# A change to a kernel

A Trainium2 kernel in raw Bass. Each change is traced through the code before it is run; then its result is given, and at the end why.

## The inputs

From the reference program:

~~~python
kernel_name = 'mk_seq_preln_d1_jaxref_r4_e9fa6a'
~~~

The reference program's inputs, by name, type and shape:

~~~text
L0_attn_x: float32 [2, 2048, 256]
L0_attn_Wq: float32 [256, 256]
L0_attn_bq: float32 [256]
L0_attn_Wk: float32 [256, 256]
L0_attn_bk: float32 [256]
L0_attn_Wv: float32 [256, 256]
L0_attn_bv: float32 [256]
L0_attn_Wo: float32 [256, 256]
L0_attn_bo: float32 [256]
L0_ffn_rW1: float32 [256, 512]
L0_ffn_rb1: float32 [512]
L0_ffn_rW2: float32 [512, 4]
L0_ffn_rb2: float32 [4]
L0_ffn_We1: float32 [4, 256, 1024]
L0_ffn_be1: float32 [4, 1024]
L0_ffn_We2: float32 [4, 1024, 256]
L0_ffn_be2: float32 [4, 256]
~~~

## The kernel

This version passes the check below. Parts that the changes do not touch are left out, as marked.

~~~python
from contextlib import ExitStack
import numpy as np
import concourse.bass as bass
from concourse import mybir
F32 = mybir.dt.float32
F32R = mybir.dt.float32r
BF16 = mybir.dt.bfloat16
ALU = mybir.AluOpType
ACT = mybir.ActivationFunctionType
AXIS = mybir.AxisListType
I32 = mybir.dt.int32
U32 = mybir.dt.uint32
P = 128
BATCH, SEQ, DIM = 2, 2048, 256
HEADS = 16
HD = DIM // HEADS
TOKENS = BATCH * SEQ
TILES = TOKENS // P
BT = 4
BLOCK = BT * P
BLOCKS = TOKENS // BLOCK
BPS = SEQ // BLOCK
ST = SEQ // P
KD = DIM // P
NHEADS = BATCH * HEADS
EXPERTS, HIDDEN, RHID = 4, 1024, 512
MH = HIDDEN // P
MR = RHID // P
# ... lines 29 to 32 left out
STACK = HD * len(Q_ROWS)
SROWS = STACK + PIECES
ROW_TILES = 2
ROW_TILE = P // ROW_TILES
SPLIT = SEQ // ROW_TILES
# ... lines 38 to 44 left out
PER_TOKEN = 2
SLOTS = 512
ST_TILES = SLOTS // P
MOE_TILES = PER_TOKEN * TOKENS // SLOTS + EXPERTS - 1
REGION = TOKENS
XS_ROWS = EXPERTS * REGION + SLOTS
GATE_AT, ID_AT, ROW = DIM, DIM + EXPERTS, DIM + 8
# ... lines 52 to 57 stand in the diff
    with engine.Fori(0, pairs - 1) as i:
        body(i, False)
    body(pairs - 1, True)
def wait_apart(engine, count, sem, value, held, held_value):
# ... lines 62 to 67 left out
def load_stack(sp, dram, which, rows, stack, n, split, signal):
    for h in range(ROW_TILES):
        toks = slice(h * SPLIT, (h + 1) * SPLIT) if split else slice(0, SEQ)
# ... lines 71 to 81 left out
    def sb(name, shape, dt=F32):
        return ctx.enter_context(nc.sbuf_tensor(name, shape, dt))
    def sem(name):
        return ctx.enter_context(nc.semaphore(name))
    x_sb, v_sb, ident, max_q, max_k = (keep[n] for n in ("x", "v", "ident", "max_q0", "max_k0"))
# ... lines 87 to 96 left out
    psum = ctx.enter_context(nc.psum_tensor("psum_project", [P, 8, BLOCK], F32))
# ... lines 98 to 100 left out
    ident_in, weights_in, biases_in, pool_set = sem("ident_in"), sem("weights_in"), sem("biases_in"), sem("pool_set")
# ... lines 102 to 113 left out
    block = ctx.enter_context(nc.Block())
# ... lines 115 to 152 left out
    def _(pool):
        nc.gpsimd.memset(half[:], -0.5).then_inc(pool_set, 1)
        nc.gpsimd.memset(v_sb[:, :, 0, :], 0.0).then_inc(pool_set, 1)
        nc.gpsimd.memset(v_sb[:, :, ST + 1, :], 0.0).then_inc(pool_set, 1)
        pool.wait_ge(pool_set, 3)
        with pool.Fori(0, pairs) as i:
            for u in range(2):
                pool.wait_ge(var_ready, 2 * i + u + 1)
                nc.gpsimd.tensor_tensor(rstd[u][:], var[u][:], half[:], ALU.pow).then_inc(rstd_ready, 1)
    @block.vector
    def _(dve):
        count = dve.alloc_register("project_count")
# ... lines 165 to 228 left out
        def transposes(n, u):
            pe.wait_ge(xn_ready, n + 1)
            if not (isinstance(n, int) and n == 0):
                pe.wait_ge(xnT_ready, n)
            for k in range(KD):
                for t in range(BT):
                    last = nc.tensor.transpose(ps_t[:, k, t * P:(t + 1) * P],
                                               xn[u][:, t, k * P:(k + 1) * P], ident[:])
            last.then_inc(t_ready, 1)
# ... lines 238 to 257 left out
def attend(nc, ctx, dram, keep):
    def sb(name, shape, dt=F32):
        return ctx.enter_context(nc.sbuf_tensor(name, shape, dt))
    def sem(name):
        return ctx.enter_context(nc.semaphore(name))
    x_sb, v_sb, o_sb, ident = (keep[n] for n in ("x", "v", "o", "ident"))
# ... lines 264 to 282 left out
    psum = ctx.enter_context(nc.psum_tensor("psum_attend", [P, 8, BLOCK], F32))
# ... lines 284 to 289 left out
    CHUNKS = (0, 2, 1, 3)
# ... lines 291 to 293 left out
    def unit(n, kb, c, ends=False):
        after = (kb > HEADS_AT + 1) + (kb > SHIFT_AT + 1 and not ends)
# ... lines 296 to 305 left out
    PARTS = 2
# ... lines 307 to 310 left out
    w_stored, pads_in = keep["w_stored"], keep["pads_in"]
# ... lines 312 to 337 left out
    block = ctx.enter_context(nc.Block())
# ... lines 339 to 396 left out
        def stage(n, u):
            nc.gpsimd.tensor_copy(v_ones[u][:, :, 0:HD], v_sb[:, ds(n, 1), 1:ST + 1, :].squeeze(1)
                                  ).then_inc(v_in, 1)
        def add_bias(b):
            for vb in range(VB):
                pool.wait_ge(v_copied, VB * b + vb + 1)
                nc.gpsimd.tensor_tensor(v_tiles(b, vb), v_tiles(b, vb),
                                        bias_v[:].rearrange("p (o h d) -> p o h d", o=1, d=HD)
                                        .broadcast_to([P, 2, HEADS, HD]), ALU.add).then_inc(v_biased, 1)
# ... lines 406 to 558 left out
    def _(pe):
        count = pe.alloc_register("attend_count")
# ... lines 561 to 627 left out
        def body(i, last):
            for u in range(2):
# ... lines 630 to 632 left out
                for kb in range(ST):
# ... lines 634 to 661 left out
                    if kb == SHIFT_AT and not ends:
                        wait_bank(shift_unit(n))
                        wait_apart(pe, count, shift_ready, n + 2, ones_set, POOL_SET)
                        transpose_shift(bank_of(shift_unit(n))[0:PIECES * ST, 0:P]).then_inc(s_ready, 1)
# ... lines 666 to 672 stand in the diff
        return ctx.enter_context(nc.semaphore(name))
    x_sb, v_sb, o_sb, ident, jump = (keep[n] for n in ("x", "v", "o", "ident", "jump"))
    w_o, w_r1_hi, w_r1_lo, w_r2, b_r1 = (keep[n] for n in ("w_o", "w_r1_hi", "w_r1_lo", "w_r2", "b_r1"))
    chosen, table = keep["chosen"], keep["table"]
# ... lines 677 to 679 left out
    o_st = sb("o_st", [P, BT, DIM])
    v_st = sb("v_st", [P, BT, DIM])
    v_halo = sb("v_halo", [P, DIM])
    attnT = sb("attnT", [P, KD, BLOCK])
# ... lines 684 to 688 left out
    xT_hi, xT_lo = (sb(n, [P, KD, BLOCK], F32R) for n in ("route_xT_hi", "route_xT_lo"))
# ... lines 690 to 692 left out
    before = sb("before", [P, 2, EXPERTS, EXPERTS])
# ... lines 694 to 697 left out
    regions, full_tiles, tile_at, expert_at, tile_slots = (numbers[:, int(a):int(b)] for a, b in zip(cuts, cuts[1:]))
# ... lines 699 to 712 left out
    count = sb("count", [P, EXPERTS])
    over = sb("over", [P, EXPERTS, STEPS])
    tiles_of = sb("tiles_of", [P, EXPERTS])
    earlier = sb("earlier", [P, EXPERTS, EXPERTS])
    first_tile = sb("first_tile", [P, EXPERTS])
    reached = sb("reached", [P, MOE_TILES, EXPERTS + 1])
    shift_of = sb("shift_of", [P, EXPERTS])
    by_expert = sb("by_expert", [P, MOE_TILES, EXPERTS])
    start_of = sb("start_of", [P, MOE_TILES])
    expert_of = sb("expert_of", [P, MOE_TILES])
    psum = ctx.enter_context(nc.psum_tensor("psum_route", [P, 8, BLOCK], F32))
# ... lines 724 to 731 left out
    a_ready = [sem(f"a_ready{m}") for m in range(KD)]
    a_copied = [sem(f"a_copied{m}") for m in range(KD)]
    o_ready, residual = sem("o_ready"), sem("residual")
    stat_step, var_ready, rstd_ready = sem("stat_step"), sem("route_var"), sem("route_rstd")
    xn_ready, t_ready, hi_ready, lo_ready = (sem(n) for n in ("route_xn", "route_t", "hi_ready", "lo_ready"))
    r_ready = [sem(f"r_ready{m}") for m in range(MR)]
    rh_ready = [sem(f"rh_ready{m}") for m in range(MR)]
# ... lines 739 to 748 stand in the diff
            return dram[name].rearrange(pattern, o=1).partition_broadcast(P)
        def load_band(i):
            if i > 0:
                sp.wait_ge(a_ready[KD - 1], i)
            sp.dma_start(band[:], dram["band"][i % BPS]).then_inc(band_in, 16)
# ... lines 754 to 760 stand in the diff
                         (numbers[:], all_partitions("numbers", "(o n) -> o n")),
                         (ids[:], dram["ids"]), (counting[:], dram["counting"])):
            sp.dma_start(dst, src).then_inc(consts_in, 16)
        for i in range(1, BLOCKS):
# ... lines 765 to 773 stand in the diff
        for u in range(XROWS):
            nc.gpsimd.memset(xrow[u][:, :, ID_AT:ROW], 0.0).then_inc(half_set, 1)
        pool.wait_ge(half_set, SETS)
        def invert(i):
            pool.wait_ge(var_ready, i + 1)
            nc.gpsimd.tensor_tensor(rstd[:], var[:], half[:], ALU.pow).then_inc(rstd_ready, 1)
        def scatter(i):
            if i == 0:
                pool.wait_ge(keep["pads_in"], 16 * (NHEADS + 1))
            pool.wait_ge(slot_ready, i + 1)
            for c in range(PER_TOKEN):
                for t in range(BT):
                    at = slot_at[i % 2][:, c * BT + t:c * BT + t + 1]
                    nc.gpsimd.indirect_dma_start(dram["xs"], bass.IndirectOffsetOnAxis(ap=at, axis=0),
                                                 xrow[i % XROWS][:, t, :], None).then_inc(scattered[i % 2], 16)
        invert(0)
        for i in range(BLOCKS):
            if i + 1 < BLOCKS:
# ... lines 792 to 799 stand in the diff
            heads, kt = (i // BPS) * HEADS, (i % BPS) * BT
            if i > 0:
                act.wait_ge(a_ready[KD - 1], i)
            def tiles(src, at, n):
# ... lines 804 to 821 left out
        def exponentials(i):
            act.wait_ge(shifted, i + 1)
            nc.scalar.activation(prob[:], below_top[:], ACT.Exp).then_inc(exp_ready, 1)
        for i in range(3):
            stage(i)
# ... lines 827 to 833 stand in the diff
                                     ).then_inc(rh_ready[m], 1)
            if i + 1 < BLOCKS:
                copy_hi(i + 1)
            act.wait_ge(lg_ready, i + 1)
            nc.scalar.activation(logitsT[:], ps_r[0], ACT.Copy).then_inc(lg_copied, 1)
            if i >= 1:
                exponentials(i - 1)
# ... lines 841 to 854 stand in the diff
        def small(instruction):
            instruction.then_inc(gate_step, 1)
            done[0] += 1
            dve.wait_ge(gate_step, done[0])
        def read_logits(i):
# ... lines 860 to 866 stand in the diff
            nc.vector.tensor_tensor(below_top[:], logits[:], top[:].unsqueeze(2).broadcast_to(per_token), ALU.subtract
# ... lines 868 to 880 left out
        def weigh(i):
            dve.wait_ge(exp_ready, i + 1)
            small(nc.vector.tensor_reduce(top[:], prob[:], axis=AXIS.X, op=ALU.add))
            small(nc.vector.reciprocal(top[:], top[:]))
            small(nc.vector.tensor_tensor(prob[:], prob[:], top[:].unsqueeze(2).broadcast_to(per_token), ALU.mult))
            small(nc.vector.tensor_tensor(xrow[i % XROWS][:, :, GATE_AT:GATE_AT + EXPERTS], prob[:], mask[:],
                                          ALU.mult))
        def give_slots(i):
# ... lines 889 to 892 left out
            nc.vector.tensor_tensor(free_slot[:], ps_total, before_block, ALU.add).then_inc(place_read, 1)
            dve.wait_ge(place_read, i + 1)
            small(nc.vector.tensor_tensor(picked[:], pick[:], place[:].unsqueeze(1).broadcast_to(per_pick), ALU.mult))
            small(nc.vector.tensor_reduce(slot[:], picked[:], axis=AXIS.X, op=ALU.add))
# ... lines 897 to 927 stand in the diff
            dve.wait_ge(o_ready, i + 1)
            nc.vector.tensor_tensor(x_sb[:, tiles, :].rearrange("p t f -> p (t f)"),
                                    ps_w.rearrange("p b f -> p (b f)"),
                                    x_sb[:, tiles, :].rearrange("p t f -> p (t f)"), ALU.add).then_inc(residual, 1)
# ... lines 932 to 943 left out
            if i >= XROWS:
                dve.wait_ge(scattered[i % 2], 16 * SCATTERS * (i // 2 - 1))
            nc.vector.tensor_copy(row[:, :, ID_AT], ids[:, tiles])
            dve.wait_ge(rstd_ready, i + 1)
            for t in range(BT):
# ... lines 949 to 954 stand in the diff
            nc.vector.tensor_tensor(xT_lo[:], ps_t, xT_hi[:].bitcast(F32), ALU.subtract).then_inc(lo_ready, 1)
            if i >= 2:
                give_slots(i - 2)
            if i + 1 < BLOCKS:
# ... lines 959 to 973 stand in the diff
            pe.wait_ge(band_in, 16 * (i + 1))
            pe.wait_ge(staged, i + 1)
            if i >= 4:
                pe.wait_ge(place_read, i - 3)
# ... lines 978 to 1004 left out
        def transposes(i):
            pe.wait_ge(xn_ready, i + 1)
            if i > 0:
                pe.wait_ge(lo_ready, i)
            for k in range(KD):
                for t in range(BT):
                    last = nc.tensor.transpose(ps_t[:, k, t * P:(t + 1) * P],
                                               xrow[i % XROWS][:, t, k * P:(k + 1) * P], ident[:])
            last.then_inc(t_ready, 1)
# ... lines 1014 to 1041 left out
        def count_slots(i):
# ... lines 1043 to 1051 left out
            for t in range(BT):
# ... lines 1053 to 1058 stand in the diff
        for i in range(BLOCKS):
# ... lines 1060 to 1064 left out
            if i + 1 < BLOCKS:
                projection(i + 1)
            if i >= 1:
# ... lines 1068 to 1312 stand in the diff
            return whole.enter_context(nc.sbuf_tensor(name, shape, dt))
        def sem(name):
            return whole.enter_context(nc.semaphore(name))
# ... lines 1316 to 1323 stand in the diff
        dram["xs"] = nc.dram_tensor("xs", (XS_ROWS, ROW), F32, kind="Internal").ap()
        with ExitStack() as tokens:
            def token_sb(name, shape, dt=F32):
                return tokens.enter_context(nc.sbuf_tensor(name, shape, dt))
# ... lines 1328 to 1332 left out
            with ExitStack() as heads:
                def head_sb(name, shape, dt=F32):
                    return heads.enter_context(nc.sbuf_tensor(name, shape, dt))
# ... lines 1336 to 1340 left out
                keep["bias_v"] = head_sb("bias_v", [P, DIM])
                keep["xnT"] = keep["o"][:, 1:NHEADS + 1].rearrange("p (b k h) t d -> p b k (h t d)", b=BLOCKS, k=KD)
                for stage in (project, attend):
# ... lines 1344 to 1354 stand in the diff
    k = np.where(np.abs(d) <= WINDOW, np.exp(-d ** 2 / np.float32(2.0 * LOCAL_STRENGTH ** 2)), np.float32(0))
    k = k / (k.sum(-1, keepdims=True, dtype=np.float32) + np.float32(EPS))
    k = (np.float32(1.0 - JUMP) * k).astype(np.float32)
# ... lines 1358 to 1370 left out
def kernel(**inputs):
# ... lines 1372 to 1382 left out
    be = np.zeros((EXPERTS, P, MH + DIM), np.float32)
# ... lines 1384 to 1405 left out
    dram = {n: nc.dram_tensor(f"in_{n}", v.shape, mybir.dt.from_np(v.dtype), kind="ExternalInput").ap()
            for n, v in arrays.items()}
    dram["out"] = nc.dram_tensor("out", (TOKENS, DIM), F32, kind="ExternalOutput").ap()
# ... lines 1409 to 1411 left out
~~~

## The check

Each version is built for the chip and then run in the instruction-level simulator with its race detector on. The run must end, and the outputs must be finite and agree with the reference within bounds. A version can fail by a data race, a semaphore race, a deadlock, NaN or inf, wrong values, a read of memory that it has not written, or a refusal by the build. The simulator fills memory that was never written with NaN and refuses most reads of bytes that still belong to an earlier tile. The race detector takes semaphore waits and drains, with what follows from them, as order. Queue order serves between TensorE's matmuls and transposes, except in the row-tile case below; on another engine it does not order a compute instruction's write after an earlier compute instruction's read, whatever the distance. It also counts as data races, when nothing orders them, two engines on one PSUM bank and 32-partition quadrant, reads included; two matmuls from different row tiles of one tiling mode into one bank and quadrant; and two Pool instructions in which different Q7 cores both read or both write the same 16 partitions, the cores being counted from each operand's start partition. A wait on an engine's compute instruction covers its earlier compute instructions. Most reads of SBUF or PSUM bytes last written under another tensor's name are refused, padding included.

## Change 1, to the kernel above

~~~diff
--- before.py
+++ after.py
@@ -52,6 +52,8 @@
 CHUNK = 512
 W_CHUNKS = 2 * DIM * HIDDEN // (P * CHUNK)
 STEPS = TOKENS // SLOTS - 1
+EARLY = PER_TOKEN * SEQ // SLOTS - EXPERTS + 1
+LATE = MOE_TILES - EARLY
 def ds(start, size):
     return bass.ds(start, size)
 def twice(engine, pairs, body):
@@ -666,7 +668,7 @@
         twice(pe, pairs, body)
         pe.wait_ge(o_copied, NHEADS + 1)
         transpose_heads(ps_tr).then_inc(last_tr, 1)
-def route(nc, ctx, dram, keep, block):
+def route_and_experts(nc, ctx, dram, keep, block):
     def sb(name, shape, dt=F32):
         return ctx.enter_context(nc.sbuf_tensor(name, shape, dt))
     def sem(name):
@@ -739,10 +741,48 @@
     lg_ready, lg_copied, lg_tr, lg_read = (sem(n) for n in ("lg_ready", "lg_copied", "lg_tr", "lg_read"))
     gate_step, shifted, exp_ready, mask_ready = (sem(n) for n in ("gate_step", "shifted", "exp_ready", "mask_ready"))
     place_ready, place_read, slot_ready = sem("place_ready"), sem("place_read"), sem("slot_ready")
-    scattered, residual_out, first_weights, table_ready = (
-        keep[n] for n in ("scattered", "residual_out", "first_weights", "table_ready"))
     CONSTS, SETS = 5, 1 + XROWS
     SCATTERS = PER_TOKEN * BT
+    HALF = BLOCKS // BATCH
+    scattered = [sem(f"scattered{u}") for u in range(2)]
+    residual_out = [sem(f"residual_out{h}") for h in range(BATCH)]
+    table_ready = sem("table_ready")
+    LAG, PS_H, H, HALVES = 2, 2, 2, 4
+    TURN = 4
+    w = keep["w"]
+    x_at = x_sb[:].rearrange("p t f -> p (t f)")
+    ends = np.cumsum([0, BT * ROW, BT * ROW, SLOTS, SLOTS, MH + DIM, MH + DIM])
+    xs0, xs1, h0, h1, biases0, biases1 = (x_at[:, int(a):int(b)] for a, b in zip(ends, ends[1:]))
+    xs = [part.rearrange("p (t f) -> p t f", f=ROW) for part in (xs0, xs1)]
+    h, biases = [h0, h1], [biases0, biases1]
+    y = [x_sb[:, HALF * BT:HALF * BT + BT, :], attnT[:].rearrange("p k (a f) -> p (k a) f", f=DIM)]
+    rows = [o_st, v_st]
+    h_hi = [sb(f"h_hi{c}", [P, SLOTS], F32R)[:] for c in range(HALVES)]
+    h_lo = [sb(f"h_lo{c}", [P, SLOTS], F32R)[:] for c in range(HALVES)]
+    xT_hi0 = keep["w_end"][:, 0:KD * SLOTS].rearrange("p (k n) -> p k n", k=KD)
+    xT = [(xT_hi0, sb("xT_lo0", [P, KD, SLOTS], F32R)[:]), (xT_hi[:], xT_lo[:])]
+    gates = [sb(f"gates{u}", [P, BT, EXPERTS]) for u in range(2)]
+    gate = [sb(f"gate{u}", [P, BT]) for u in range(2)]
+    token = [sb(f"token{u}", [P, BT], U32) for u in range(2)]
+    full = sb("full", [P, EXPERTS])
+    first_full = sb("first_full", [P, EXPERTS])
+    taken = sb("taken", [P, EXPERTS])
+    ps_x = psum[:, 2:4, :]
+    ps_h = [psum[:, 4 + c, :] for c in range(PS_H)]
+    ps_y = [psum[:, 6:8, :], psum[:, 0:2, :]]
+    xs_in = [sem(f"xs_in{u}") for u in range(2)]
+    biases_in = [sem(f"biases_in{u}") for u in range(2)]
+    w1_in = [sem(f"w1_in{u}") for u in range(2)]
+    w2_in = [sem(f"w2_in{u}") for u in range(2)]
+    x_tr, x_hi, x_lo = sem("x_tr"), sem("x_hi"), sem("x_lo")
+    prepared, prep_step = sem("prepared"), sem("prep_step")
+    h_ready, gelu_done, h_hi_ready, h_lo_ready, h_used = (
+        sem(n) for n in ("h_ready", "gelu_done", "h_hi_ready", "h_lo_ready", "h_used"))
+    y_read, y_gated, y_summed = (sem(n) for n in ("y_read", "y_gated", "y_summed"))
+    gathered, out_stored = sem("gathered"), sem("out_stored")
+    W1 = W_CHUNKS // 2
+    ROUNDS = HALF // 2
+    LAST_LOGITS, LAST_GATES, LAST_SLOTS, LATE_TABLE = 0, 1, 3, 4
     @block.sync
     def _(sp):
         def all_partitions(name, pattern):
@@ -754,7 +794,7 @@
         def store_residual(i):
             sp.wait_ge(residual, i + 1)
             sp.dma_start(dram["out"].rearrange("(n p) f -> p n f", p=P)[:, i * BT:(i + 1) * BT, :],
-                         x_sb[:, i * BT:(i + 1) * BT, :]).then_inc(residual_out, 16)
+                         x_sb[:, i * BT:(i + 1) * BT, :]).then_inc(residual_out[i // HALF], 16)
         load_band(0)
         for dst, src in ((b_r2[:], all_partitions("rb2", "(o e) -> o e")),
                          (before[:], all_partitions("before", "(o c) e j -> o c e j")),
@@ -765,9 +805,42 @@
             load_band(i)
             store_residual(i - 1)
         sp.wait_ge(staged, BLOCKS)
-        sp.dma_start(keep["w"][0][:].bitcast(F32), dram["w_split"][0:W_CHUNKS].rearrange("c p s f -> p c s f")
-                     ).then_inc(first_weights, 16)
+        def load_tile(i):
+            u = i % 2
+            if i == 0:
+                sp.wait_ge(residual_out[0], 16 * HALF)
+                sp.wait_ge(table_ready, 1)
+                for parity in range(2):
+                    sp.wait_ge(scattered[parity], 16 * SCATTERS * ROUNDS)
+            elif i == EARLY:
+                sp.wait_ge(table_ready, 2)
+                for parity in range(2):
+                    sp.wait_ge(scattered[parity], 16 * SCATTERS * BLOCKS // 2)
+            start = sp.value_load(table[0:1, 0, i:i + 1], min_val=0, max_val=EXPERTS * REGION)
+            expert = sp.value_load(table[0:1, 1, i:i + 1], min_val=0, max_val=EXPERTS - 1)
+            if i >= 2:
+                sp.wait_ge(x_tr, i - 1)
+                sp.wait_ge(prepared, i - 1)
+            sp.dma_start(xs[u], dram["xs"][ds(start, SLOTS), :].rearrange("(t p) f -> p t f", p=P)
+                         ).then_inc(xs_in[u], 16)
+            if i >= 2:
+                sp.wait_ge(h_ready, MH * (i - 1))
+            sp.dma_start(w[u][:, 0:W1].bitcast(F32),
+                         dram["w_split"][ds(expert * W_CHUNKS, W1)].rearrange("c p s f -> p c s f")
+                         ).then_inc(w1_in[u], 16)
+            if i >= 2:
+                sp.wait_ge(h_used, MH * (i - 1))
+            sp.dma_start(w[u][:, W1:].bitcast(F32),
+                         dram["w_split"][ds(expert * W_CHUNKS + W1, W_CHUNKS - W1)].rearrange("c p s f -> p c s f")
+                         ).then_inc(w2_in[u], 16)
+            if i >= 2:
+                sp.wait_ge(gelu_done, MH * (i - 1))
+                sp.wait_ge(y_read, i - 1)
+            sp.dma_start(biases[u], dram["be"][ds(expert, 1)].squeeze(0)).then_inc(biases_in[u], 16)
+        load_tile(0)
         store_residual(BLOCKS - 1)
+        for i in range(1, MOE_TILES):
+            load_tile(i)
     @block.gpsimd
     def _(pool):
         nc.gpsimd.memset(half[:], -0.5).then_inc(half_set, 1)
@@ -792,8 +865,36 @@
                 invert(i + 1)
             if i >= 2:
                 scatter(i - 2)
-        for i in range(BLOCKS - 2, BLOCKS):
-            scatter(i)
+        scatter(BLOCKS - 2)
+        def gather_rows(i):
+            u = i % 2
+            pool.wait_ge(prepared, i + 1)
+            if i == 0:
+                pool.wait_ge(residual_out[0], 16 * HALF)
+                pool.wait_ge(a_ready[KD - 1], BLOCKS)
+            else:
+                pool.wait_ge(out_stored, 16 * BT * i)
+            if i == EARLY:
+                pool.wait_ge(residual_out[1], 16 * HALF)
+            for t in range(BT):
+                nc.gpsimd.indirect_dma_start(rows[u][:, t, :], None, dram["out"],
+                                             bass.IndirectOffsetOnAxis(ap=token[u][:, t:t + 1], axis=0),
+                                             bounds_check=TOKENS - 1, oob_is_err=False).then_inc(gathered, 16)
+        def store_rows(i):
+            u = i % 2
+            pool.wait_ge(y_summed, i + 1)
+            for t in range(BT):
+                nc.gpsimd.indirect_dma_start(dram["out"],
+                                             bass.IndirectOffsetOnAxis(ap=token[u][:, t:t + 1], axis=0),
+                                             y[u][:, t, :], None,
+                                             bounds_check=TOKENS - 1, oob_is_err=False).then_inc(out_stored, 16)
+        gather_rows(0)
+        scatter(BLOCKS - 1)
+        store_rows(0)
+        for i in range(1, MOE_TILES):
+            gather_rows(i)
+            store_rows(i)
+        pool.wait_ge(out_stored, 16 * BT * MOE_TILES)
     @block.scalar
     def _(act):
         def stage(i):
@@ -827,7 +928,16 @@
             copy_heads(i)
             if i == 1:
                 copy_hi(0)
+        def split_x(i):
+            act.wait_ge(x_tr, i + 1)
+            if i == 1:
+                act.wait_ge(r_ready[MR - 1], BLOCKS)
+            if i >= 2:
+                act.wait_ge(h_ready, MH * (i - 1))
+            nc.scalar.activation(xT[i % 2][0], ps_x, ACT.Copy).then_inc(x_hi, 1)
         for i in range(BLOCKS):
+            if i == BLOCKS - 1:
+                split_x(0)
             for m in range(MR):
                 act.wait_ge(r_ready[m], i + 1)
                 nc.scalar.activation(rh[:, m, :], ps_r[m % 2], ACT.Gelu, bias=b_r1[:, m:m + 1]
@@ -841,14 +951,29 @@
             if i + 3 < BLOCKS:
                 stage(i + 3)
                 copy_heads(i + 3)
-        exponentials(BLOCKS - 1)
+        def gelu(i, m):
+            s = MH * i + m
+            act.wait_ge(h_ready, s + 1)
+            if s < H:
+                act.wait_ge(residual_out[0], 16 * HALF)
+            else:
+                act.wait_ge(h_lo_ready, s - H + 1)
+            nc.scalar.activation(h[m % H], ps_h[m % PS_H], ACT.Gelu, bias=biases[i % 2][:, m:m + 1]
+                                 ).then_inc(gelu_done, 1)
+        for i in range(MOE_TILES):
+            act.wait_ge(biases_in[i % 2], 16 * (i // 2 + 1))
+            for m in range(MH):
+                if m == TURN + LAG and i + 1 < MOE_TILES:
+                    split_x(i + 1)
+                gelu(i, m)
+                if i == 0 and m == LAST_GATES:
+                    exponentials(BLOCKS - 1)
     @block.vector
     def _(dve):
         done = [0]
         per_token = [P, BT, EXPERTS]
         versus = [P, BT, EXPERTS, EXPERTS]
         per_pick = [P, PER_TOKEN, BT, EXPERTS]
-        per_tile = [P, MOE_TILES, EXPERTS]
         pairwise = [P, EXPERTS, EXPERTS]
         dve.wait_ge(half_set, SETS)
         dve.wait_ge(consts_in, 16 * CONSTS)
@@ -860,7 +985,7 @@
             dve.wait_ge(lg_tr, i + 1)
             nc.vector.tensor_reduce(logits[:], ps_r[1].rearrange("p (c j e) -> p c e j", c=BT, j=MR)[:, :, 0:EXPERTS, :],
                                     axis=AXIS.X, op=ALU.add).then_inc(lg_read, 1)
-        def gate(i):
+        def choose(i):
             dve.wait_ge(lg_read, i + 1)
             small(nc.vector.tensor_tensor(logits[:], logits[:], b_r2[:].unsqueeze(1).broadcast_to(per_token), ALU.add))
             small(nc.vector.tensor_reduce(top[:], logits[:], axis=AXIS.X, op=ALU.max))
@@ -897,31 +1022,48 @@
             if i >= 2:
                 dve.wait_ge(scattered[i % 2], 16 * SCATTERS * (i // 2))
             nc.vector.tensor_copy(slot_at[i % 2][:], slot[:].rearrange("p c t -> p (c t)")).then_inc(slot_ready, 1)
-        def tabulate():
+        def list_tiles(first_of, first, n, taken_of):
+            per_tile = [P, n, EXPERTS]
+            upto, pick_of, by = reached[:, 0:n], chosen[:, first:first + n], by_expert[:, 0:n]
+            starts, experts_of = start_of[:, 0:n], expert_of[:, 0:n]
+            small(nc.vector.memset(upto, 0.0))
+            small(nc.vector.tensor_tensor(upto[:, :, 0:EXPERTS], tile_at[:, 0:n].unsqueeze(2).broadcast_to(per_tile),
+                                          first_of.unsqueeze(1).broadcast_to(per_tile), ALU.is_ge))
+            small(nc.vector.tensor_tensor(pick_of, upto[:, :, 0:EXPERTS], upto[:, :, 1:EXPERTS + 1], ALU.subtract))
+            if taken_of is None:
+                small(nc.vector.scalar_tensor_tensor(shift_of[:], first_of, -float(SLOTS), regions, ALU.mult, ALU.add))
+            else:
+                small(nc.vector.tensor_tensor(shift_of[:], taken_of, first_of, ALU.subtract))
+                small(nc.vector.scalar_tensor_tensor(shift_of[:], shift_of[:], float(SLOTS), regions, ALU.mult, ALU.add))
+            small(nc.vector.tensor_tensor(by, pick_of, shift_of[:].unsqueeze(1).broadcast_to(per_tile), ALU.mult))
+            small(nc.vector.tensor_reduce(starts, by, axis=AXIS.X, op=ALU.add))
+            small(nc.vector.tensor_tensor(starts, starts, tile_slots[:, 0:n], ALU.add))
+            small(nc.vector.tensor_scalar_min(starts, starts, float(EXPERTS * REGION)))
+            small(nc.vector.tensor_copy(table[:, 0, first:first + n], starts))
+            small(nc.vector.tensor_tensor(by, pick_of, expert_at.unsqueeze(1).broadcast_to(per_tile), ALU.mult))
+            small(nc.vector.tensor_reduce(experts_of, by, axis=AXIS.X, op=ALU.add))
+            nc.vector.tensor_copy(table[:, 1, first:first + n], experts_of).then_inc(table_ready, 1)
+        def sum_earlier(out, tiles):
+            small(nc.vector.tensor_tensor(earlier[:], before[:, 1], tiles.unsqueeze(1).broadcast_to(pairwise), ALU.mult))
+            small(nc.vector.tensor_reduce(out, earlier[:], axis=AXIS.X, op=ALU.add))
+        def count_tiles(out, op):
+            per_step = [P, EXPERTS, STEPS]
             small(nc.vector.tensor_tensor(count[:], free_slot[:], regions, ALU.subtract))
-            small(nc.vector.tensor_tensor(over[:], count[:].unsqueeze(2).broadcast_to([P, EXPERTS, STEPS]),
-                                          full_tiles.unsqueeze(1).broadcast_to([P, EXPERTS, STEPS]), ALU.is_gt))
-            small(nc.vector.tensor_reduce(tiles_of[:], over[:], axis=AXIS.X, op=ALU.add))
-            small(nc.vector.tensor_scalar_add(tiles_of[:], tiles_of[:], 1.0))
-            small(nc.vector.tensor_tensor(earlier[:], before[:, 1], tiles_of[:].unsqueeze(1).broadcast_to(pairwise),
-                                          ALU.mult))
-            small(nc.vector.tensor_reduce(first_tile[:], earlier[:], axis=AXIS.X, op=ALU.add))
-            small(nc.vector.memset(reached[:], 0.0))
-            small(nc.vector.tensor_tensor(reached[:, :, 0:EXPERTS], tile_at.unsqueeze(2).broadcast_to(per_tile),
-                                          first_tile[:].unsqueeze(1).broadcast_to(per_tile), ALU.is_ge))
-            small(nc.vector.tensor_tensor(chosen[:], reached[:, :, 0:EXPERTS], reached[:, :, 1:EXPERTS + 1],
-                                          ALU.subtract))
-            small(nc.vector.scalar_tensor_tensor(shift_of[:], first_tile[:], -float(SLOTS), regions, ALU.mult, ALU.add))
-            small(nc.vector.tensor_tensor(by_expert[:], chosen[:], shift_of[:].unsqueeze(1).broadcast_to(per_tile),
-                                          ALU.mult))
-            small(nc.vector.tensor_reduce(start_of[:], by_expert[:], axis=AXIS.X, op=ALU.add))
-            small(nc.vector.tensor_tensor(start_of[:], start_of[:], tile_slots, ALU.add))
-            small(nc.vector.tensor_scalar_min(start_of[:], start_of[:], float(EXPERTS * REGION)))
-            small(nc.vector.tensor_copy(table[:, 0, :], start_of[:]))
-            small(nc.vector.tensor_tensor(by_expert[:], chosen[:], expert_at.unsqueeze(1).broadcast_to(per_tile),
-                                          ALU.mult))
-            small(nc.vector.tensor_reduce(expert_of[:], by_expert[:], axis=AXIS.X, op=ALU.add))
-            nc.vector.tensor_copy(table[:, 1, :], expert_of[:]).then_inc(table_ready, 1)
+            small(nc.vector.tensor_tensor(over[:], count[:].unsqueeze(2).broadcast_to(per_step),
+                                          full_tiles.unsqueeze(1).broadcast_to(per_step), op))
+            small(nc.vector.tensor_reduce(out, over[:], axis=AXIS.X, op=ALU.add))
+        def list_early():
+            count_tiles(full[:], ALU.is_ge)
+            sum_earlier(first_full[:], full[:])
+            list_tiles(first_full[:], 0, EARLY, None)
+            small(nc.vector.tensor_scalar(taken[:], first_full[:], -1.0, float(EARLY), ALU.mult, ALU.add))
+            small(nc.vector.tensor_scalar_max(taken[:], taken[:], 0.0))
+            small(nc.vector.tensor_tensor(taken[:], taken[:], full[:], ALU.min))
+        def list_late():
+            count_tiles(tiles_of[:], ALU.is_gt)
+            small(nc.vector.scalar_tensor_tensor(tiles_of[:], tiles_of[:], 1.0, taken[:], ALU.add, ALU.subtract))
+            sum_earlier(first_tile[:], tiles_of[:])
+            list_tiles(first_tile[:], EARLY, LATE, taken[:])
         def normalise(i):
             tiles = slice(i * BT, (i + 1) * BT)
             row = xrow[i % XROWS]
@@ -949,6 +1091,51 @@
                 last = nc.vector.tensor_scalar(row[:, t, 0:DIM], x_sb[:, i * BT + t, :],
                                                mv[:, t, 0:1], rstd[:, t:t + 1], ALU.subtract, ALU.mult)
             last.then_inc(xn_ready, 1)
+        def split_x(i):
+            dve.wait_ge(x_hi, i + 1)
+            hi, lo = xT[i % 2]
+            nc.vector.tensor_tensor(lo, ps_x, hi.bitcast(F32), ALU.subtract).then_inc(x_lo, 1)
+        def prepare(i):
+            u = i % 2
+            dve.wait_ge(xs_in[u], 16 * (i // 2 + 1))
+            nc.vector.tensor_tensor(gates[u][:], xs[u][:, :, GATE_AT:GATE_AT + EXPERTS],
+                                    chosen[:, i].unsqueeze(1).broadcast_to([P, BT, EXPERTS]), ALU.mult
+                                    ).then_inc(prep_step, 1)
+            if i >= 2:
+                dve.wait_ge(out_stored, 16 * BT * (i - 1))
+            dve.wait_ge(prep_step, 2 * i + 1)
+            nc.vector.tensor_reduce(gate[u][:], gates[u][:], axis=AXIS.X, op=ALU.add).then_inc(prep_step, 1)
+            nc.vector.tensor_copy(token[u][:], xs[u][:, :, ID_AT]).then_inc(prepared, 1)
+        def halves(i, m):
+            s = MH * i + m
+            if s >= HALVES:
+                dve.wait_ge(h_used, s - HALVES + 1)
+            dve.wait_ge(gelu_done, s + 1)
+            nc.vector.tensor_copy(h_hi[m % HALVES], h[m % H]).then_inc(h_hi_ready, 1)
+            dve.wait_ge(h_hi_ready, s + 1)
+            nc.vector.tensor_tensor(h_lo[m % HALVES], h[m % H], h_hi[m % HALVES].bitcast(F32),
+                                    ALU.subtract).then_inc(h_lo_ready, 1)
+        def add_bias(i):
+            u = i % 2
+            dve.wait_ge(h_used, MH * (i + 1))
+            if i == 0:
+                dve.wait_ge(residual_out[1], 16 * HALF)
+            elif i >= 2:
+                dve.wait_ge(out_stored, 16 * BT * (i - 1))
+            nc.vector.tensor_tensor(y[u], ps_y[u].rearrange("p b (t f) -> p (b t) f", f=DIM),
+                                    biases[u][:, MH:].unsqueeze(1).broadcast_to([P, BT, DIM]), ALU.add
+                                    ).then_inc(y_read, 1)
+        def weigh_rows(i):
+            u = i % 2
+            dve.wait_ge(y_read, i + 1)
+            dve.wait_ge(prep_step, 2 * i + 2)
+            nc.vector.tensor_tensor(y[u], y[u], gate[u][:].unsqueeze(2).broadcast_to([P, BT, DIM]), ALU.mult
+                                    ).then_inc(y_gated, 1)
+        def accumulate(i):
+            u = i % 2
+            dve.wait_ge(y_gated, i + 1)
+            dve.wait_ge(gathered, 16 * BT * (i + 1))
+            nc.vector.tensor_tensor(y[u], y[u], rows[u][:], ALU.add).then_inc(y_summed, 1)
         normalise(0)
         for i in range(BLOCKS):
             dve.wait_ge(hi_ready, i + 1)
@@ -959,15 +1146,40 @@
                 normalise(i + 1)
             else:
                 read_logits(i - 1)
+                split_x(0)
+                prepare(0)
             if i >= 1:
-                gate(i - 1)
+                choose(i - 1)
                 weigh(i - 1)
+            if i == HALF + 1:
+                list_early()
         give_slots(BLOCKS - 2)
-        read_logits(BLOCKS - 1)
-        gate(BLOCKS - 1)
-        weigh(BLOCKS - 1)
-        give_slots(BLOCKS - 1)
-        tabulate()
+        for i in range(MOE_TILES):
+            for m in range(MH):
+                if m == TURN + LAG and i + 1 < MOE_TILES:
+                    split_x(i + 1)
+                halves(i, m)
+                if i >= 1:
+                    if m == 1:
+                        add_bias(i - 1)
+                    elif m == 2:
+                        weigh_rows(i - 1)
+                    elif m == 3:
+                        accumulate(i - 1)
+                elif m == LAST_LOGITS:
+                    read_logits(BLOCKS - 1)
+                elif m == LAST_GATES:
+                    choose(BLOCKS - 1)
+                elif m == LAST_SLOTS:
+                    weigh(BLOCKS - 1)
+                    give_slots(BLOCKS - 1)
+                elif m == LATE_TABLE:
+                    list_late()
+                if m == TURN + LAG and i + 1 < MOE_TILES:
+                    prepare(i + 1)
+        add_bias(MOE_TILES - 1)
+        weigh_rows(MOE_TILES - 1)
+        accumulate(MOE_TILES - 1)
     @block.tensor
     def _(pe):
         def heads(i):
@@ -1053,6 +1265,51 @@
                 last = nc.tensor.matmul(ps_total, counting[:, 1, :], cells[:, t * EXPERTS:(t + 1) * EXPERTS],
                                         start=False, stop=t == BT - 1)
             last.then_inc(place_ready, 1)
+        def tile_transposes(i):
+            u = i % 2
+            pe.wait_ge(xs_in[u], 16 * (i // 2 + 1))
+            if i == 0:
+                pe.wait_ge(residual, BLOCKS)
+            else:
+                pe.wait_ge(x_lo, i)
+            for k in range(KD):
+                for t in range(BT):
+                    last = nc.tensor.transpose(ps_x[:, k, t * P:(t + 1) * P], xs[u][:, t, k * P:(k + 1) * P], ident[:])
+            last.then_inc(x_tr, 1)
+        def hidden(i, m):
+            u, s = i % 2, MH * i + m
+            if m == 0:
+                pe.wait_ge(x_lo, i + 1)
+                pe.wait_ge(w1_in[u], 16 * (i // 2 + 1))
+            if s >= PS_H:
+                pe.wait_ge(gelu_done, s - PS_H + 1)
+            hi, lo = xT[u]
+            at = (m % 4) * P
+            terms = [(c, xx, k) for c, xx in ((0, hi), (0, lo), (1, hi)) for k in range(KD)]
+            for j, (c, xx, k) in enumerate(terms):
+                last = nc.tensor.matmul(ps_h[m % PS_H], w[u][:, 2 * k + m // 4, c, at:at + P], xx[:, k, :],
+                                        start=j == 0, stop=j == len(terms) - 1)
+            last.then_inc(h_ready, 1)
+        def output(i, m):
+            u, s = i % 2, MH * i + m
+            if m == 0:
+                pe.wait_ge(w2_in[u], 16 * (i // 2 + 1))
+                if i == 0:
+                    pe.wait_ge(lg_read, BLOCKS)
+                elif i == 1:
+                    pe.wait_ge(place_read, BLOCKS)
+                else:
+                    pe.wait_ge(y_read, i - 1)
+            pe.wait_ge(h_lo_ready, s + 1)
+            chunk, at = W1 + m // 2, (m % 2) * DIM
+            for t in range(BT):
+                toks = slice(t * P, (t + 1) * P)
+                for j, (hs, c) in enumerate(((h_hi, 0), (h_hi, 1), (h_lo, 0))):
+                    last = nc.tensor.matmul(ps_y[u][:, t // 2, (t % 2) * DIM:(t % 2 + 1) * DIM],
+                                            hs[m % HALVES][:, toks], w[u][:, chunk, c, at:at + DIM],
+                                            start=m == 0 and j == 0 and t % 2 == 0,
+                                            stop=m == MH - 1 and j == 2 and t % 2 == 1)
+            last.then_inc(h_used, 1)
         heads(0)
         projection(0)
         heads(1)
@@ -1068,245 +1325,25 @@
                 transpose_logits(i - 1)
             if i + 2 < BLOCKS:
                 heads(i + 2)
+            if i == BLOCKS - 1:
+                tile_transposes(0)
             router(i)
         count_slots(BLOCKS - 2)
+        hidden(0, 0)
         router_logits(BLOCKS - 1)
+        hidden(0, 1)
         transpose_logits(BLOCKS - 1)
-        count_slots(BLOCKS - 1)
-def experts(nc, ctx, dram, keep, block):
-    def sb(name, shape, dt=F32):
-        return ctx.enter_context(nc.sbuf_tensor(name, shape, dt))
-    def sem(name):
-        return ctx.enter_context(nc.semaphore(name))
-    LAG, PS_H, H, HALVES = 2, 2, 2, 4
-    TURN = 4
-    ident, w, chosen, table = (keep[n] for n in ("ident", "w", "chosen", "table"))
-    xs = [sb(f"xs{u}", [P, BT, ROW]) for u in range(2)]
-    biases = [sb(f"biases{u}", [P, MH + DIM]) for u in range(2)]
-    xT = [(sb(f"xT_hi{u}", [P, KD, SLOTS], F32R), sb(f"xT_lo{u}", [P, KD, SLOTS], F32R)) for u in range(2)]
-    h = [sb(f"h{c}", [P, SLOTS]) for c in range(H)]
-    h_hi = [sb(f"h_hi{c}", [P, SLOTS], F32R) for c in range(HALVES)]
-    h_lo = [sb(f"h_lo{c}", [P, SLOTS], F32R) for c in range(HALVES)]
-    gates = [sb(f"gates{u}", [P, BT, EXPERTS]) for u in range(2)]
-    gate = [sb(f"gate{u}", [P, BT]) for u in range(2)]
-    token = [sb(f"token{u}", [P, BT], U32) for u in range(2)]
-    rows = [sb(f"rows{u}", [P, BT, DIM]) for u in range(2)]
-    y = [sb(f"y{u}", [P, BT, DIM]) for u in range(2)]
-    psum = ctx.enter_context(nc.psum_tensor("psum_experts", [P, 8, BLOCK], F32))
-    ps_h = [psum[:, c, :] for c in range(PS_H)]
-    ps_x = psum[:, 2:4, :]
-    ps_y = [psum[:, 4 + 2 * u:6 + 2 * u, :] for u in range(2)]
-    scattered, residual_out, first_weights, table_ready = (
-        keep[n] for n in ("scattered", "residual_out", "first_weights", "table_ready"))
-    xs_in = [sem(f"xs_in{u}") for u in range(2)]
-    biases_in = [sem(f"biases_in{u}") for u in range(2)]
-    w1_in = [sem(f"w1_in{u}") for u in range(2)]
-    w2_in = [sem(f"w2_in{u}") for u in range(2)]
-    x_tr, x_hi, x_lo = sem("x_tr"), sem("x_hi"), sem("x_lo")
-    prepared, prep_step = sem("prepared"), sem("prep_step")
-    h_ready, gelu_done, hi_ready, lo_ready, h_used = (
-        sem(n) for n in ("h_ready", "gelu_done", "h_hi_ready", "h_lo_ready", "h_used"))
-    y_read, y_gated, y_summed = (sem(n) for n in ("y_read", "y_gated", "y_summed"))
-    rows_set, gathered, out_stored = sem("rows_set"), sem("gathered"), sem("out_stored")
-    W1 = W_CHUNKS // 2
-    SCATTERS = PER_TOKEN * BT * BLOCKS // 2
-    @block.sync
-    def _(sp):
-        for u in range(2):
-            sp.wait_ge(scattered[u], 16 * SCATTERS)
-        for i in range(MOE_TILES):
-            u = i % 2
-            if i == 0:
-                start, expert = 0, 0
-            else:
-                sp.wait_ge(table_ready, 1)
-                start = sp.value_load(table[0:1, 0, i:i + 1], min_val=0, max_val=EXPERTS * REGION)
-                expert = sp.value_load(table[0:1, 1, i:i + 1], min_val=0, max_val=EXPERTS - 1)
-            if i >= 2:
-                sp.wait_ge(x_tr, i - 1)
-                sp.wait_ge(prepared, i - 1)
-            sp.dma_start(xs[u][:], dram["xs"][ds(start, SLOTS), :].rearrange("(t p) f -> p t f", p=P)
-                         ).then_inc(xs_in[u], 16)
-            if i >= 1:
-                if i >= 2:
-                    sp.wait_ge(h_ready, MH * (i - 1))
-                sp.dma_start(w[u][:, 0:W1].bitcast(F32),
-                             dram["w_split"][ds(expert * W_CHUNKS, W1)].rearrange("c p s f -> p c s f")
-                             ).then_inc(w1_in[u], 16)
-                if i >= 2:
-                    sp.wait_ge(h_used, MH * (i - 1))
-                sp.dma_start(w[u][:, W1:].bitcast(F32),
-                             dram["w_split"][ds(expert * W_CHUNKS + W1, W_CHUNKS - W1)].rearrange("c p s f -> p c s f")
-                             ).then_inc(w2_in[u], 16)
-            if i >= 2:
-                sp.wait_ge(gelu_done, MH * (i - 1))
-                sp.wait_ge(y_read, i - 1)
-            sp.dma_start(biases[u][:], dram["be"][ds(expert, 1)].squeeze(0)).then_inc(biases_in[u], 16)
-    @block.gpsimd
-    def _(pool):
-        pool.wait_ge(table_ready, 1)
-        for u in range(2):
-            pool.wait_ge(scattered[u], 16 * SCATTERS)
-        for u in range(2):
-            nc.gpsimd.memset(rows[u][:], 0.0).then_inc(rows_set, 1)
-        pool.wait_ge(rows_set, 2)
-        pool.wait_ge(residual_out, 16 * BLOCKS)
-        for i in range(MOE_TILES):
-            u = i % 2
-            pool.wait_ge(prepared, i + 1)
-            if i >= 1:
-                pool.wait_ge(out_stored, 16 * BT * i)
-            for t in range(BT):
-                nc.gpsimd.indirect_dma_start(rows[u][:, t, :], None, dram["out"],
-                                             bass.IndirectOffsetOnAxis(ap=token[u][:, t:t + 1], axis=0),
-                                             bounds_check=TOKENS - 1, oob_is_err=False).then_inc(gathered, 16)
-            pool.wait_ge(y_summed, i + 1)
-            for t in range(BT):
-                nc.gpsimd.indirect_dma_start(dram["out"],
-                                             bass.IndirectOffsetOnAxis(ap=token[u][:, t:t + 1], axis=0),
-                                             y[u][:, t, :], None,
-                                             bounds_check=TOKENS - 1, oob_is_err=False).then_inc(out_stored, 16)
-        pool.wait_ge(out_stored, 16 * BT * MOE_TILES)
-    @block.scalar
-    def _(act):
-        def split_x(i):
-            act.wait_ge(x_tr, i + 1)
-            if i >= 2:
-                act.wait_ge(h_ready, MH * (i - 1))
-            nc.scalar.activation(xT[i % 2][0][:], ps_x, ACT.Copy).then_inc(x_hi, 1)
-        split_x(0)
-        for i in range(MOE_TILES):
-            act.wait_ge(biases_in[i % 2], 16 * (i // 2 + 1))
-            for m in range(MH):
-                s = MH * i + m
-                if m == TURN + LAG and i + 1 < MOE_TILES:
-                    split_x(i + 1)
-                act.wait_ge(h_ready, s + 1)
-                if s >= H:
-                    act.wait_ge(lo_ready, s - H + 1)
-                nc.scalar.activation(h[m % H][:], ps_h[m % PS_H], ACT.Gelu, bias=biases[i % 2][:, m:m + 1]
-                                     ).then_inc(gelu_done, 1)
-    @block.vector
-    def _(dve):
-        def split_x(i):
-            dve.wait_ge(x_hi, i + 1)
-            hi, lo = xT[i % 2]
-            nc.vector.tensor_tensor(lo[:], ps_x, hi[:].bitcast(F32), ALU.subtract).then_inc(x_lo, 1)
-        def prepare(i):
-            u = i % 2
-            dve.wait_ge(xs_in[u], 16 * (i // 2 + 1))
-            nc.vector.tensor_tensor(gates[u][:], xs[u][:, :, GATE_AT:GATE_AT + EXPERTS],
-                                    chosen[:, i].unsqueeze(1).broadcast_to([P, BT, EXPERTS]), ALU.mult
-                                    ).then_inc(prep_step, 1)
-            if i >= 2:
-                dve.wait_ge(out_stored, 16 * BT * (i - 1))
-            dve.wait_ge(prep_step, 2 * i + 1)
-            nc.vector.tensor_reduce(gate[u][:], gates[u][:], axis=AXIS.X, op=ALU.add).then_inc(prep_step, 1)
-            nc.vector.tensor_copy(token[u][:], xs[u][:, :, ID_AT]).then_inc(prepared, 1)
-        def halves(i, m):
-            s = MH * i + m
-            if s >= HALVES:
-                dve.wait_ge(h_used, s - HALVES + 1)
-            dve.wait_ge(gelu_done, s + 1)
-            nc.vector.tensor_copy(h_hi[m % HALVES][:], h[m % H][:]).then_inc(hi_ready, 1)
-            dve.wait_ge(hi_ready, s + 1)
-            nc.vector.tensor_tensor(h_lo[m % HALVES][:], h[m % H][:], h_hi[m % HALVES][:].bitcast(F32),
-                                    ALU.subtract).then_inc(lo_ready, 1)
-        def add_bias(i):
-            u = i % 2
-            dve.wait_ge(h_used, MH * (i + 1))
-            if i >= 2:
-                dve.wait_ge(out_stored, 16 * BT * (i - 1))
-            nc.vector.tensor_tensor(y[u][:], ps_y[u].rearrange("p b (t f) -> p (b t) f", f=DIM),
-                                    biases[u][:, MH:].unsqueeze(1).broadcast_to([P, BT, DIM]), ALU.add
-                                    ).then_inc(y_read, 1)
-        def weigh(i):
-            u = i % 2
-            dve.wait_ge(y_read, i + 1)
-            dve.wait_ge(prep_step, 2 * i + 2)
-            nc.vector.tensor_tensor(y[u][:], y[u][:], gate[u][:].unsqueeze(2).broadcast_to([P, BT, DIM]), ALU.mult
-                                    ).then_inc(y_gated, 1)
-        def accumulate(i):
-            u = i % 2
-            dve.wait_ge(y_gated, i + 1)
-            dve.wait_ge(gathered, 16 * BT * (i + 1))
-            nc.vector.tensor_tensor(y[u][:], y[u][:], rows[u][:], ALU.add).then_inc(y_summed, 1)
-        split_x(0)
-        prepare(0)
-        for i in range(MOE_TILES):
-            for m in range(MH):
-                if m == TURN + LAG and i + 1 < MOE_TILES:
-                    split_x(i + 1)
-                halves(i, m)
-                if i >= 1:
-                    if m == 1:
-                        add_bias(i - 1)
-                    elif m == 2:
-                        weigh(i - 1)
-                    elif m == 3:
-                        accumulate(i - 1)
-                if m == TURN + LAG and i + 1 < MOE_TILES:
-                    prepare(i + 1)
-        add_bias(MOE_TILES - 1)
-        weigh(MOE_TILES - 1)
-        accumulate(MOE_TILES - 1)
-    @block.tensor
-    def _(pe):
-        def transposes(i):
-            u = i % 2
-            pe.wait_ge(xs_in[u], 16 * (i // 2 + 1))
-            if i >= 1:
-                pe.wait_ge(x_lo, i)
-            for k in range(KD):
-                for t in range(BT):
-                    last = nc.tensor.transpose(ps_x[:, k, t * P:(t + 1) * P], xs[u][:, t, k * P:(k + 1) * P], ident[:])
-            last.then_inc(x_tr, 1)
-        def hidden(i, m):
-            u, s = i % 2, MH * i + m
-            if m == 0:
-                pe.wait_ge(x_lo, i + 1)
-                if i == 0:
-                    pe.wait_ge(first_weights, 16)
-                else:
-                    pe.wait_ge(w1_in[u], 16 * ((i + 1) // 2))
-            if s >= PS_H:
-                pe.wait_ge(gelu_done, s - PS_H + 1)
-            hi, lo = xT[u]
-            at = (m % 4) * P
-            terms = [(c, xx, k) for c, xx in ((0, hi), (0, lo), (1, hi)) for k in range(KD)]
-            for j, (c, xx, k) in enumerate(terms):
-                last = nc.tensor.matmul(ps_h[m % PS_H], w[u][:, 2 * k + m // 4, c, at:at + P], xx[:, k, :],
-                                        start=j == 0, stop=j == len(terms) - 1)
-            last.then_inc(h_ready, 1)
-        def output(i, m):
-            u, s = i % 2, MH * i + m
-            if m == 0:
-                if i >= 1:
-                    pe.wait_ge(w2_in[u], 16 * ((i + 1) // 2))
-                if i >= 2:
-                    pe.wait_ge(y_read, i - 1)
-            pe.wait_ge(lo_ready, s + 1)
-            chunk, at = W1 + m // 2, (m % 2) * DIM
-            for t in range(BT):
-                toks = slice(t * P, (t + 1) * P)
-                for j, (hs, c) in enumerate(((h_hi, 0), (h_hi, 1), (h_lo, 0))):
-                    last = nc.tensor.matmul(ps_y[u][:, t // 2, (t % 2) * DIM:(t % 2 + 1) * DIM],
-                                            hs[m % HALVES][:, toks], w[u][:, chunk, c, at:at + DIM],
-                                            start=m == 0 and j == 0 and t % 2 == 0,
-                                            stop=m == MH - 1 and j == 2 and t % 2 == 1)
-            last.then_inc(h_used, 1)
-        transposes(0)
-        for m in range(LAG):
-            hidden(0, m)
         for i in range(MOE_TILES):
             for m in range(MH):
                 if m == TURN and i + 1 < MOE_TILES:
-                    transposes(i + 1)
+                    tile_transposes(i + 1)
                 if m + LAG < MH:
                     hidden(i, m + LAG)
                 elif i + 1 < MOE_TILES:
                     hidden(i + 1, m + LAG - MH)
                 output(i, m)
+                if i == 0 and m == LAST_GATES:
+                    count_slots(BLOCKS - 1)
 def program(nc, dram):
     with ExitStack() as whole:
         def sb(name, shape, dt=F32):
@@ -1316,8 +1353,7 @@
         keep = {
             "x": sb("x_sb", [P, TILES, DIM]), "ident": sb("ident_sb", [P, P]), "jump": sb("jump_sb", [P, P]),
             "chosen": sb("chosen", [P, MOE_TILES, EXPERTS]), "table": sb("table", [P, 2, MOE_TILES], I32),
-            "w_stored": sem("w_stored"), "pads_in": sem("pads_in"), "scattered": [sem(f"scattered{u}") for u in range(2)],
-            "residual_out": sem("residual_out"), "first_weights": sem("first_weights"), "table_ready": sem("table_ready"),
+            "w_stored": sem("w_stored"), "pads_in": sem("pads_in"),
         }
         dram["qk_pieces"] = nc.dram_tensor("qk_pieces", (2, NHEADS, HD, PIECES, SEQ), F32, kind="Internal").ap()
         dram["w_split"] = nc.dram_tensor("w_split", (EXPERTS * W_CHUNKS, P, 2, CHUNK), F32, kind="Internal").ap()
@@ -1344,11 +1380,9 @@
                     with ExitStack() as ctx:
                         stage(nc, ctx, dram, keep)
             keep["w"] = [token_sb(f"w{u}", [P, W_CHUNKS, 2, CHUNK], F32R) for u in range(2)]
-            token_sb("o_end", [P, NHEADS * (ST + 2) * HD + (NHEADS + 1) * ST * HD - 4 * W_CHUNKS * CHUNK])
-            with nc.Block() as block:
-                for stage in (route, experts):
-                    with ExitStack() as ctx:
-                        stage(nc, ctx, dram, keep, block)
+            keep["w_end"] = token_sb("w_end", [P, NHEADS * (ST + 2) * HD + (NHEADS + 1) * ST * HD - 4 * W_CHUNKS * CHUNK], F32R)
+            with nc.Block() as block, ExitStack() as ctx:
+                route_and_experts(nc, ctx, dram, keep, block)
 def local_band():
     q, t = np.arange(SEQ)[:, None], np.arange(SEQ)[None, :]
     d = (q - t).astype(np.float32)
~~~

### Trace

1. Hunks in order.
 - `EARLY`, `LATE` are new constants.
 - `route` becomes `route_and_experts`, so one function holds both stages.
 - Expert buffers become views: `xs`, `h`, `biases` and `y[0]` in `x_sb`, `y[1]` in `attnT`, `rows` in `o_st`/`v_st`, `xT` in `w_end` and the route's `xT_hi`/`xT_lo`. New: `h_hi`, `h_lo`, `xT_lo0`, `gates`, `gate`, `token`, `full`, `first_full`, `taken`.
 - PSUM: `ps_x` banks 2-3, `ps_h` 4-5, `ps_y` 6-7 and 0-1.
 - SP: `residual_out` split in two, `load_tile` added.
 - Pool: gathers and stores interleave with the last scatters.
 - ACT, DVE, PE: tile 0 starts inside route block 7, and the table is made in two parts.
 - `experts` is removed; `o_end` becomes `w_end` in F32R.

2. Constants. BLOCKS = 8, HALF = 4, MOE_TILES = 16 + 3 = 19, EARLY = 8 - 4 + 1 = 5, LATE = 14. Are there always 5 full tiles after block 3? There are 4096 picks over four experts, each losing at most 511, so at least 2052 slots sit in full tiles; in units of 512 that is 5 tiles. Ceiling tiles sum to at most 19, so at most 14 remain late.

3. Views. `ends` totals 2·1056 + 2·512 + 2·264 = 3664 floats, below HALF·BT·DIM = 4096, where `y[0]` begins. `w_end` has 9216 + 8448 - 16384 = 1280 elements and `xT_hi0` takes 1024. `attnT` gives [P, 4, 256]. The SBUF growth for halves and `xT_lo0` is about 20 KiB; the full sum cannot be formed from the printed lines.

4. Is `x_sb` blocks 0-3 still read when `load_tile(0)` writes it? SP waits `residual_out[0]` at 64, exactly stores 0-3. DVE's `normalise` reads precede the slots of block 3, and `scattered[parity]` at 16·8·2 = 256 follows those. Could block 4's increments fill that count early? `give_slots(4)` waits `scattered[0]` at 256 before releasing them, and `give_slots(5)` does likewise for parity 1. The count is exact. `h` is guarded by `residual_out[0]` plus `h_ready`, which lies behind `x_lo`.

5. `y[0]` overlays block 4. `add_bias(0)` waits `residual_out[1]` at 64, stores 4-7 complete. DVE's own read in `normalise(4)` is separated by many `small` waits. `y[1]` overwrites `attnT`, whose last reader is projection 7; DVE waited `o_ready` 8 for it.

6. `rows` overlay `o_st`/`v_st`. `gather_rows(0)` waits `a_ready[KD - 1]` at BLOCKS, after `heads(7)`. Rows skipped by the bounds check keep finite values of earlier tiles rather than zeros; the scatter skips the same rows.

7. `w_end` and `w` cover the old v and o bytes. ACT's `split_x(0)` writes `xT_hi0` after `x_tr`, which follows `xs_in[0]`, which follows SP's `wait_ge(staged, BLOCKS)`. That closes the write after the staging reads. PE's first read of `xT_hi0` follows ACT's write under `w_end`'s own name.

8. `xT[1]`: ACT `split_x(1)` waits `r_ready[MR - 1]` at 8, so router 7 has read `xT_hi` and `xT_lo`. DVE writes `xT_lo` only after `x_hi` 2. At i >= 2 the wait is `h_ready` 8(i - 1), i.e. all of `hidden(i - 2)`.

9. PSUM. The bank definitions at lines 724-731 are left out, so old owners are inferred from the waits only. `tile_transposes(0)` waits `residual` 8 (banks 2-3). `hidden(0, 0)` waits `x_lo` 1, behind DVE's block 7 `xT_lo` subtract, which itself followed `hi_ready` 8. `output(0, 0)` waits `lg_read` 8 for banks 6-7, `output(1, 0)` waits `place_read` 8 for banks 0-1, and later ones wait `y_read`. ACT and DVE on `ps_x` are ordered by `x_hi`. `start` is set once per bank of `ps_y`.

10. Can the start of tile 0 deadlock? PE at i = 7: `transpose_logits(6)`, `tile_transposes(0)`, `router(7)`. The transposes need `xs_in[0]`, hence `table_ready` 1 (DVE block 5, after `give_slots(3)`) and the scatters of blocks 0-3 (Pool i <= 5). DVE at i = 7 does `read_logits(6)` before `split_x(0)`, and ACT does `split_x(0)` before its router Gelu. PE then runs `router(7)`, `count_slots(6)`, `hidden(0, 0)`, `router_logits(7)`, `hidden(0, 1)`, `transpose_logits(7)`. Each wait points back.

11. Tile 0 by hand. m=0: DVE `halves(0, 0)` needs `gelu_done` 1, then `read_logits(7)` needs `lg_tr` 8; PE's `output(0, 0)` then proceeds. m=1: DVE `halves`, `choose(7)`; ACT after `gelu(0, 1)` runs `exponentials(7)` on `shifted` 8; PE after `output(0, 1)` runs `count_slots(7)`. m=3: `halves(0, 3)` needs `hidden(0, 3)`, issued before `count_slots(7)`; `weigh(7)` and `give_slots(7)` follow. Pool is then at `scatter(7)`, having passed `gather_rows(0)` on `prepared` 1. m=4: `list_late`. No cycle.

12. Tile 1: `add_bias(0)`, `weigh_rows(0)`, `accumulate(0)` at m = 1, 2, 3 release `store_rows(0)`; `prepare(2)` at m = 6 waits `out_stored` 64. `load_tile(2)` waits `x_tr` 1, `prepared` 1, then `h_ready`, `h_used`, `gelu_done` 8 and `y_read` 1, all reachable. Tile 5 waits `table_ready` 2 and `scattered` 512 each. Tile 18 repeats the pattern, and three closing calls finish it.

13. Tables. `list_early` sees `free_slot` through block 3. `full` counts thresholds reached with `is_ge`, against `is_gt` plus 1 for ceilings. `taken` = min(max(5 - first, 0), full). Late start = regions + 512·(taken - first + tile). Early and late write disjoint columns of `table` and `chosen`, so SP's `value_load` does not collide. Reused scratch is separated by `small`; the last unawaited copy of `list_early` is covered by later `gate_step` waits.

14. DRAM. Early tiles hold only rows scattered by blocks 0-3 and tokens below 2048, while later scatters use other `xs` rows and stores 4-7 other `out` rows. If indirect transfers counted as whole tensors, the eight unordered scatters in one block would already overlap, so actual rows decide. `gather_rows(5)` waits `residual_out[1]` before second-half tokens. Pool serialises gathers and stores through `out_stored`. The Trainium skill's DMA page says only the full increment shows landed data, and these waits use full sums.

15. Operands: PSUM is touched only by PE, ACT and DVE; `token` is U32 as before; F32R views are written by ACT and DVE. `gate(i)` was renamed `choose`, so the list `gate` hides no function.

16. Forecast: no fault found. The riskiest access is the DMA of tile 0 into `x_sb` while route still runs, closed by `sp.wait_ge(residual_out[0], 16 * HALF)` with the `scattered` waits. The remaining doubt lies in the unseen PSUM layout and space total. A pass is expected.

Verdict before the run: it passes the check (chance of passing: 80 in 100).

### Result

The version passed the check. It also gave the right result on a Trainium2 chip.

## Why change 1 passed

A near version failed with a data race:

~~~text
RaceCondition: Single-core race (core 0)
WRITE(xrow3) without proper synchronization with prior op READ(xrow3) that updates scattered1 to 464, but this WRITE only waited on scattered1 >= 384. The prior op is SDMA packets on SWDGE queue 0 (qPoolDynamic) engines 0,1,2,3,4,5,6,7,8,9,10,11,12,13,14,15 (#64 on engine 0).
Prior Instruction I-6653 :  PL DMACopy out=[dt.float32@xs_set:[[264, 16896], [1, 264]]] in=[dt.float32@xrow3_set:[[1056, 128], [1, 264]], dt.uint32@slot_at1_set+4:[[8, 128], [1, 1]], R[Pool_last_index_6651]] queue=qPoolDynamic mode=Copy oob_is_err=True cce_op=AluOpType.bypass single_packet=False ant_dge_precooked=False  update:S[scattered1]+=16
[cut]
~~~

From that version to this one:

~~~diff
--- before.py
+++ after.py
@@ -1172,6 +1172,6 @@
                     choose(BLOCKS - 1)
                 elif m == LAST_SLOTS:
+                    weigh(BLOCKS - 1)
                     give_slots(BLOCKS - 1)
-                    weigh(BLOCKS - 1)
                 elif m == LATE_TABLE:
                     list_late()
~~~

One place where it breaks is tile 0's `LAST_SLOTS` step, where block 7's last routing work sits between expert steps. `weigh(BLOCKS - 1)` writes the gate columns of `xrow[i % XROWS]`. `give_slots(BLOCKS - 1)` ends with the copy into `slot_at` that does `.then_inc(slot_ready, 1)`, and Pool's `scatter` starts on `pool.wait_ge(slot_ready, i + 1)` and sends whole `xrow` rows. With `weigh` first, its write is earlier on DVE than that increment and inside `small`, so it has finished before the scatter can start.

The near version swaps the two lines. Its message fits: for i = 7 the parity is 1, blocks 1, 3 and 5 give 3 × 128 = 384, which is the wait in `give_slots` (`16 * SCATTERS * (i // 2)`) and the 384 that the message reports. 464 is 384 + 5 × 16, the fifth scatter of block 7, and `slot_at1_set+4` is c = 1, t = 0. The unordered write is the gate write of `weigh(7)`: the message prints only the reading DMA, but after the wait for 384 in `give_slots(7)` no other printed line writes `xrow3`, and the swap is the only difference. The message fits the rule: a compute instruction's write needs semaphore waits or drains, with what follows from them, covering a DMA's earlier read. There the scatter could also carry gates not yet written.

The trace in hindsight. The forecast rested mostly on steps 4, 10, 11 and 14. Step 11 gives the order that matters, "`weigh(7)` and `give_slots(7)` follow", but only as part of a deadlock check; it never asks whether the `xrow` write precedes the release of the scatter, and step 16 names the tile 0 DMA into `x_sb` as the riskiest access. So the real risk was passed by, not closed.

Steps 3 (space) and 9 (PSUM owners) lean on left-out lines; step 14 infers from existing scatters that actual rows decide. The check's pass settles those doubts for the simulator, and the separate chip run shows a right result there. The counts 256, 512, 64, 3664 and 1280 recompute as written.

To carry over. When the last block's work is spread into another stage's loop, check that each write to a row buffer still comes before the increment that releases the DMA reading that buffer, here `weigh` before `give_slots`.
